# A change to a kernel

A Trainium2 kernel in Tile. Each change is traced through the code before it is run; then its result is given, and at the end why.

## The inputs

The reference program's inputs, by name, type and shape:

~~~text
x: float32 [8, 256, 128]
ctx_1024: float32 [8, 1601, 128]
mask_BxS2_bf0: bool [8, 1601]
g_xattn: float32 [1]
g_ffn: float32 [1]
L0_xattn_Wq: float32 [128, 1024]
L0_xattn_bq: float32 [1024]
L0_xattn_Wk: float32 [128, 1024]
L0_xattn_bk: float32 [1024]
L0_xattn_Wv: float32 [128, 1024]
L0_xattn_bv: float32 [1024]
L0_xattn_Wo: float32 [1024, 128]
L0_xattn_bo: float32 [128]
L0_ffn_W1: float32 [8, 128, 512]
L0_ffn_b1: float32 [8, 512]
L0_ffn_W2: float32 [8, 512, 128]
L0_ffn_b2: float32 [8, 128]
L0_ffn_Wr: float32 [128, 8]
L0_ffn_br: float32 [8]
~~~

## The kernel

This version passes the check below. Parts that the changes do not touch are left out, as marked.

~~~python
from contextlib import ExitStack
import concourse.bass as bass
import concourse.tile as tile
from concourse import mybir
from concourse.masks import make_identity
from concourse._compat import with_exitstack
F32 = mybir.dt.float32
BF16 = mybir.dt.bfloat16
U8 = mybir.dt.uint8
I32 = mybir.dt.int32
AF = mybir.ActivationFunctionType
ALU = mybir.AluOpType
AX = mybir.AxisListType
PSUM = bass.MemoryType.PSUM
P = 128
B, S, D = 8, 256, 128
SK = 1601
H, DK = 16, 64
E, FF = 8, 512
NPAIR = B // 2
NC = H // 2
NHC = FF // P
EPS = 1e-5
NEG = -1e30
NEG_ALL = -1e29
N = B * S
NT = N // P
NA = 5
NDYN = NT - NA - 1
NFULL = 12
# ... lines 31 to 33 left out
HB = P // 2
BLOCK = ((0, 1), (3, 2))
U0, K0, K1, U1, SW = 1, 2, 130, 386, 387
# ... lines 37 to 41 left out
):
    nc = tc.nc
    const = ctx.enter_context(tc.tile_pool(name="const", bufs=1))
    p1 = ctx.enter_context(tc.tile_pool(name="p1", bufs=1))
    p2 = ctx.enter_context(tc.tile_pool(name="p2", bufs=2))
    p4 = ctx.enter_context(tc.tile_pool(name="p4", bufs=4))
    p5 = ctx.enter_context(tc.tile_pool(name="p5", bufs=5))
    ps_s = ctx.enter_context(tc.tile_pool(name="ps_s", bufs=1, space=PSUM))
# ... lines 50 to 52 left out
    banks = [ps_s.tile([P, 2, 512], F32, tag=f"sc{b}", name=f"sc_{b}") for b in range(2)]
    def misc(name):
        return ps_m.tile([P, 512], F32, tag="misc", name=name)
    def free_order(ins, key):
        tc.declare_no_dep(ins.ins, group=key, reason="rows of their own")
        tc.add_to_no_dep_group(key, ins.ins)
    x_sb = [const.tile([P, 4, D], F32, name=f"x_{p}") for p in range(NPAIR)]
    NATT = NC + 4
    AT_C_SB = NATT * 512
    AT_W = AT_C_SB + NPAIR * 4 * D
    arena = const.tile([P, AT_W + 3 * H * DK], F32, name="arena")
    att = arena[:, 0:AT_C_SB]
    c_sb = [
        arena[:, AT_C_SB + p * 4 * D : AT_C_SB + (p + 1) * 4 * D].rearrange("p (t d) -> p t d", d=D)
        for p in range(NPAIR)
    ]
    def load_x(eng, p):
        for at, t, lo in ((slice(0, P), 0, 0), (slice(0, HB), 1, P + HB), (slice(HB, P), 1, P)):
            eng.dma_start(
                out=x_sb[p][at, t::2],
                in_=x[2 * p : 2 * p + 2, lo : lo + at.stop - at.start].rearrange("b q d -> q b d"),
            )
    def load_c(eng, p):
        for b in range(2):
            eng.dma_start(
                out=c_sb[p][:, 2 * b : 2 * b + 2], in_=cx[2 * p + b, 0:S, :].rearrange("(t p) d -> p t d", p=P)
# ... lines 79 to 86 left out
    mask_sb = const.tile([P, B, S], U8, name="mask_sb")
# ... lines 88 to 90 left out
    load_x(nc.sync, 0)
    load_c(nc.scalar, 0)
    for i, b_ in enumerate((bq, bk, bv)):
        nc.scalar.dma_start(out=brow[i * NC : (i + 1) * NC, :], in_=b_.rearrange("(c p) -> c p", p=P))
# ... lines 95 to 102 stand in the diff
    mhalf = const.tile([P, 4], F32, name="mhalf")
    nc.vector.memset(mhalf, -0.5)
    half = const.tile([P, 2], F32, name="half")
    nc.vector.memset(half, 0.5)
    warm = const.tile([P, 4], F32, name="warm")
    nc.scalar.activation(warm, mhalf, AF.Exp)
    ksum = rows[:, NT - B : NT, 0 : 2 * D]
    TAIL = SK % S
    def keys_at(lo):
        return cx[:, lo : lo + S, :].rearrange("b (p k) d -> p b (k d)", k=2)
    def add_keys(i):
        if i < SK // S - 1:
            nc.gpsimd.dma_start(out=ksum, in_=keys_at(i * S), accum_op=ALU.add)
        else:
            nc.gpsimd.dma_start(
                out=ksum[0:TAIL, :, 0:D], in_=cx[:, SK - TAIL : SK, :].rearrange("b p d -> p b d"), accum_op=ALU.add
            )
    load_x(nc.sync, 1)
    load_c(nc.sync, 1)
    nc.sync.dma_start(out=ksum, in_=keys_at(SK - TAIL - S))
    nc.sync.dma_start(out=wo_sb, in_=wo.rearrange("(c p) d -> p c d", p=P))
    nc.sync.dma_start(out=g_sb[:, 0:1], in_=g_x.partition_broadcast(P))
    nc.sync.dma_start(out=g_sb[:, 1:2], in_=g_f.partition_broadcast(P))
    for t in range(4):
        nc.sync.dma_start(out=br4[:, t * E : (t + 1) * E], in_=br.rearrange("(o e) -> o e", o=1))
    nc.sync.dma_start(out=bo_sb, in_=bo.partition_broadcast(P))
    nc.sync.dma_start(out=wr_sb, in_=wr)
    nc.sync.dma_start(out=b2_sb, in_=b2)
    for p in range(2, NPAIR):
        load_x(nc.sync, p)
        load_c(nc.sync, p)
    causal0 = [const.tile([P, HB * (u + 1)], BF16, name=f"causal0_{u}") for u in range(2)]
    causal1 = const.tile([P, S], BF16, name="causal1")
    for keys in (*causal0, causal1):
        nc.gpsimd.memset(keys, 0.0)
    def visible(keys, low, high):
        for part, first_key in ((keys, high - HB), (keys[0:HB], low)):
            if first_key == low:
                nc.gpsimd.memset(part, 0.0)
            nc.gpsimd.affine_select(
                out=part,
                in_=part,
                compare_op=ALU.is_ge,
                fill=NEG,
                base=first_key,
                pattern=[[-1, keys.shape[-1]]],
                channel_multiplier=1,
            )
    visible(causal0[0], 0, 0)
    visible(causal0[1], HB, HB)
    visible(causal1[:, P:S], HB, 0)
# ... lines 154 to 158 left out
    bias0 = [const.tile([P, B, K0 + HB * (u + 1)], BF16, name=f"bias0_{u}") for u in range(2)]
    bias = const.tile([P, B, S], BF16, name="bias")
    def keep_awake(n):
        ps = ps_t.tile([P, 512], F32, tag="pt", name="awake")
        for _ in range(n):
            nc.tensor.matmul(ps, lhsT=ones_bf, rhs=ones_bf[:, 0:1].to_broadcast([P, 512]), start=True, stop=True)
    def bias_vectors():
        bt_ps = misc("bt_ps")
        nc.tensor.transpose(bt_ps[:, 0:NB], brow, ident[0:NB, 0:NB])
        nc.vector.tensor_copy(bT, bt_ps[:, 0:NB])
        nc.vector.tensor_scalar(bqT, bT[:, 0:NC], 0.125, None, ALU.mult)
    def plain_constants():
        nc.vector.memset(ones_bf, 1.0)
        nc.vector.memset(ones, 1.0)
        for e in range(E):
            nc.vector.memset(rank[:, e : e + 1], float(E - e))
        nc.vector.memset(upto, 0.0)
        for e in range(E):
# ... lines 177 to 182 stand in the diff
        for b in range(2):
            nc.vector.memset(banks[b][:, :, U1 : U1 + 1], -NEG_ALL)
            nc.vector.memset(banks[b][0:HB, :, K0 + HB : K1], NEG)
# ... lines 186 to 206 stand in the diff
        nc.vector.tensor_scalar(bo_sb, bo_sb, tg[:, 0:1], None, ALU.mult)
        nc.scalar.activation(wo_sb, wo_sb, AF.Identity, scale=tg[:, 0:1])
    wrc = const.tile([P, E], F32, name="wrc")
    br_bc = const.tile([P, E], F32, name="br_bc")
    def router_constants():
        ps = misc("wr_ps")
        nc.tensor.matmul(ps[:, 0:E], lhsT=ones, rhs=wr_sb, start=True, stop=True)
        nc.tensor.matmul(ps[:, E : 2 * E], lhsT=ones[0:1, :], rhs=br4[:, 0:E], start=True, stop=True)
        nc.vector.scalar_tensor_tensor(wrc, ps[:, 0:E], -1.0 / D, wr_sb, ALU.mult, ALU.add)
        nc.vector.tensor_copy(br_bc, ps[:, E : 2 * E])
    def more_constants():
        nc.vector.tensor_copy(
            ws[:, :, FF + AT_B1 : FF + AT_B1 + NHC],
            bT[:, 3 * NC : 3 * NC + E * NHC].rearrange("p (e c) -> p e c", c=NHC),
        )
        nc.vector.tensor_scalar(rb1, bT[:, 3 * NC : 3 * NC + E * NHC], 0.0, None, ALU.max)
# ... lines 223 to 225 left out
    before = const.tile([P, P], BF16, name="before")
    def counted(name, shape, pattern, base=0, mult=0):
        i = const.tile([P, *shape], I32, name=f"{name}_i")
        f = const.tile([P, *shape], F32, name=name)
        made.append((i, f, pattern, base, mult))
        return i, f
    made = []
    _, first = counted("first", [E], [[N, E]])
    _, fills = counted("fills", [E, NFULL], [[0, E], [P, NFULL]], P)
    _, num_i = counted("num_i", [NDYN, E], [[1, NDYN], [0, E]])
    _, num_e = counted("num_e", [NDYN, E], [[0, NDYN], [1, E]])
    token_i, token = counted("token", [NT], [[P, NT]], 0, 1)
# ... lines 238 to 249 stand in the diff
        nc.vector.tensor_copy(rows[:, :, 2 * D : 2 * D + 1].bitcast(I32), token_i.unsqueeze(2))
    cb = [const.tile([P, E], F32, name=f"cb_{p}") for p in range(NPAIR + 1)]
    store = dram.tile([E * N, ROW], F32, name="store")
    out_rows = out.rearrange("b s d -> (b s) d")
# ... lines 254 to 260 stand in the diff
        fill(0)
        nc.sync.dma_start(out=ws[:, :, 0:FF], in_=w1.rearrange("e d f -> d e f"))
        for e in range(E):
            nc.sync.dma_start(
                out=ws[:, e, FF : 2 * FF].rearrange("p (c d) -> p c d", d=D),
                in_=w2[e].rearrange("(c p) d -> p c d", p=P),
            )
    def fill(i):
        n = E * N // (2 * P) // NFILL
        nc.sync.dma_start(out=by_part[:, n * i : n * (i + 1)], in_=blank.unsqueeze(1).to_broadcast([P, n, 2 * ROW]))
    def other(e):
        part = ws[:, e, FF + AT_C : FF + AT_C + D]
        pr = p1.tile([P, NHC, D], F32, tag="rest", name=f"pr_{e}")
        w = ws[:, e, FF : 2 * FF].rearrange("p (c d) -> p c d", d=D)
        r = rb1[:, e * NHC : (e + 1) * NHC].unsqueeze(2).to_broadcast([P, NHC, D])
        nc.gpsimd.tensor_tensor(pr, w, r, ALU.mult)
        nc.gpsimd.tensor_tensor(pr[:, 0:2], pr[:, 0:2], pr[:, 2:4], ALU.add)
        nc.gpsimd.tensor_tensor(part, pr[:, 0], pr[:, 1], ALU.add)
# ... lines 279 to 293 stand in the diff
            z = zero[:, e : e + 2]
            nc.gpsimd.tensor_tensor(z, total.unsqueeze(1).to_broadcast([P, 2, D]), z, ALU.subtract)
            nc.gpsimd.tensor_scalar(part[:, e : e + 2], z, tg[:, 1:2], None, ALU.mult)
            yield
    z0 = const.tile([B, D], F32, name="z0")
    z_rows = dram.tile([B, D], F32, name="z_rows")
    zb = const.tile([P, B, D], F32, name="zb")
    def join_keys():
        nc.gpsimd.tensor_tensor(ksum[:, :, 0:D], ksum[:, :, 0:D], ksum[:, :, D : 2 * D], ALU.add)
    def mean_value():
        cm_ps = misc("cm_ps")
        for b in range(B):
            nc.tensor.matmul(cm_ps[:, b : b + 1], lhsT=ksum[:, b, 0:D], rhs=ones[:, 0:1], start=True, stop=True)
        cm = const.tile([P, B], F32, name="cm")
        nc.vector.tensor_scalar(cm, cm_ps[:, 0:B], 1.0 / SK, None, ALU.mult)
        yield
        vm_ps = misc("vm_ps")
        for c in range(NC):
            nc.tensor.matmul(
                vm_ps[:, c * B : (c + 1) * B], lhsT=wv_sb[:, c * P : (c + 1) * P], rhs=cm, start=True, stop=True
            )
        vm = const.tile([P, NC, B], F32, name="vm")
        nc.vector.tensor_copy(vm.rearrange("p c b -> p (c b)"), vm_ps[:, 0 : NC * B])
        yield
        z_ps = misc("z_ps")
        for c in range(NC):
            nc.tensor.matmul(z_ps[0:B, 0:D], lhsT=vm[:, c], rhs=wo_sb[:, c], start=(c == 0), stop=(c == NC - 1))
        nc.vector.tensor_copy(z0, z_ps[0:B, 0:D])
        nc.sync.dma_start(out=z_rows, in_=z0)
        nc.sync.dma_start(out=zb, in_=z_rows.partition_broadcast(P))
        yield
    ln = {}
    def ln_stats(key, src, t):
        if t == 0:
            st = p2.tile([P, 4, 6], F32, tag="ln_st", name=f"st_{key}")
            mv = p2.tile([P, 4, 2], F32, tag="ln_mv", name=f"mv_{key}")
            ln[key] = st, mv
# ... lines 331 to 345 stand in the diff
            nc.scalar.activation(
                dst[:, t], src[:, t], AF.Identity, bias=shift[:, t : t + 1], scale=rstd[:, t : t + 1]
            )
    def transposed(dst, src, name):
        ps = misc(f"tr_{name}")
        for t in range(4):
            nc.tensor.transpose(ps[:, t * P : (t + 1) * P], src[:, t], ident)
        nc.vector.tensor_copy(dst, ps)
    xT, cT, qT, kT, vS, attT, umask = {}, {}, {}, {}, {}, {}, {}
    xn = {}
    def prologue_c(p):
        cT[p] = p2.tile([P, 512], F32, tag="cT", name=f"cT_{p}")
        transposed(cT[p], c_sb[p], f"c{p}")
    def prologue_apply(p):
        xn[p] = p1.tile([P, 4, D], F32, tag="xn", name=f"xn_{p}")
        ln_apply(f"x{p}", xn[p], x_sb[p])
    def prologue_x(p):
        xT[p] = p2.tile([P, 512], F32, tag="xT", name=f"xT_{p}")
        transposed(xT[p], xn.pop(p), f"x{p}")
    def add_bo(p):
        nc.gpsimd.tensor_tensor(x_sb[p], x_sb[p], bo_sb.unsqueeze(1).to_broadcast([P, 4, D]), ALU.add)
    NG = NC * NPAIR
    def query(g):
        p, c = g // NC, g % NC
        ps = misc(f"q_{g}")
        nc.tensor.matmul(ps, lhsT=wq_sb[:, c * P : (c + 1) * P], rhs=xT[p], start=True, stop=True)
        qT[g] = p2.tile([P, 512], F32, tag="qT", name=f"qT_{g}")
        nc.scalar.activation(qT[g], ps, AF.Identity, bias=bqT[:, c : c + 1], scale=0.125)
    def key(g):
        p, c = g // NC, g % NC
        ps = misc(f"k_{g}")
        nc.tensor.matmul(ps, lhsT=wk_sb[:, c * P : (c + 1) * P], rhs=cT[p], start=True, stop=True)
        kT[g] = p2.tile([P, 512], F32, tag="kT", name=f"kT_{g}")
        nc.scalar.activation(kT[g], ps, AF.Identity, bias=bT[:, NC + c : NC + c + 1])
    def value(n):
        h, t = n // 4, n % 4
        if t == 0:
            vS[h] = p2.tile([P, 4, 512], F32, tag="v", name=f"v_{h}")
# ... lines 384 to 390 left out
    def biases(g):
        for b in range(2):
            for u, keys in enumerate(bias0):
                for j in range(2):
                    r = slice(HB * j, HB * (j + 1))
                    nc.tensor.matmul(
                        banks[b][HB * u : HB * (u + 1), j, 0 : keys.shape[-1]],
                        lhsT=ident_bf[r, r],
                        rhs=keys[r, 2 * (g // NC) + b],
                        start=True,
                        stop=False,
                    )
    def scores(g, b):
        q, k, s = qT[g], kT[g], banks[b]
        for t, at in enumerate((K0, K1)):
            for u in range(2):
                n = HB * (BLOCK[t][u] + 1)
                for j in range(2):
                    r = slice(DK * j, DK * (j + 1))
                    lo = b * S + t * P + HB * u
                    nc.tensor.matmul(
                        s[HB * u : HB * (u + 1), j, at : at + n],
                        lhsT=q[r, lo : lo + HB],
                        rhs=k[r, b * S : b * S + n],
                        start=(t == 1),
                        stop=True,
                    )
        m = nmax[g, b] = p4.tile([P, 2, 2], F32, tag="nmax", name=f"nmax_{g}_{b}")
        nc.vector.tensor_reduce(m[:, 0], s[:, :, U0:K1], AX.X, ALU.max, negate=True)
        for j in range(2):
            nc.vector.tensor_tensor_reduce(
                out=s[:, j, K1:U1],
                in0=s[:, j, K1:U1],
                in1=bias[:, 2 * (g // NC) + b],
                scale=-1.0,
                scalar=-NEG_ALL,
                op0=ALU.add,
                op1=ALU.min,
                accum_out=m[:, 1, j : j + 1],
            )
    def exps(g, b, part=None):
        if part != 1:
            prob[g, b] = p5.tile([P, 2, SW], F32, tag="prob", name=f"prob_{g}_{b}")
            ssum[g, b] = p4.tile([P, 2, 2], F32, tag="ssum", name=f"ssum_{g}_{b}")
        s, m, pr, sm = banks[b], nmax[g, b], prob[g, b], ssum[g, b]
        for t, (lo, hi) in enumerate(((U0, K1), (K1, SW))):
            if part == 1 - t:
                continue
            for j in range(2):
                nc.scalar.activation(
                    pr[:, j, lo:hi],
                    s[:, j, lo:hi],
                    AF.Exp,
                    bias=m[:, t, j : j + 1],
                    scale=-1.0 if t else 1.0,
                    accum_out=sm[:, t, j : j + 1],
                )
        if part != 0:
            del nmax[g, b]
    def normalized(g, b):
        pr = prob[g, b]
        rs = p4.tile([P, 2, 2], F32, tag="rs", name=f"rs_{g}_{b}")
        nc.vector.reciprocal(rs, ssum.pop((g, b)))
        if g % NC == 0:
            p = g // NC
            if b == 0:
                umask[p] = p2.tile([P, 4], F32, tag="um", name=f"um_{p}")
            nc.gpsimd.tensor_copy(umask[p][:, 2 * b : 2 * b + 1], pr[:, 0, U0 : U0 + 1])
            nc.gpsimd.tensor_copy(umask[p][:, 2 * b + 1 : 2 * b + 2], pr[:, 0, U1 : U1 + 1])
        for t, (lo, hi) in enumerate(((K0, K1), (K1, U1))):
            r = rs[:, t].unsqueeze(2).to_broadcast([P, 2, hi - lo])
            nc.gpsimd.tensor_tensor(pr[:, :, lo:hi], pr[:, :, lo:hi], r, ALU.mult)
    def turn(g, i):
        b, j = i // 2, i % 2
        pr = prob[g, b]
        ps = ps_t.tile([P, 512], F32, tag="pt", name=f"pt_{g}_{i}")
        for n in range(3):
            nc.tensor.transpose(ps[:, n * P : (n + 1) * P], pr[:, j, K0 + n * P : K0 + (n + 1) * P], ident)
        pt = p5.tile([P, 3 * P], F32, tag="probT", name=f"probT_{g}_{i}")
        nc.vector.tensor_copy(pt, ps[:, 0 : 3 * P])
        probT[g, i] = pt
        if j == 1:
            prob.pop((g, b))
    def values_of(g, b, o):
        v, c = vS[g // 4], g % NC
        for n in range(2):
            for j in range(2):
                cols = slice((c % 4) * P + DK * j, (c % 4) * P + DK * (j + 1))
                nc.tensor.matmul(
                    o[DK * j : DK * (j + 1), n * P : S],
                    lhsT=v[:, 2 * b + n, cols],
                    rhs=probT[g, 2 * b + j][:, 0:S] if n == 0 else probT[g, 2 * b + j][:, S : S + P],
                    start=(n == 0),
                    stop=(n == 1),
                )
# ... lines 486 to 500 stand in the diff
                zb[:, 2 * p + b : 2 * p + b + 1].to_broadcast([P, 2, D]),
                umask[p][:, 2 * b : 2 * b + 2].unsqueeze(2).to_broadcast([P, 2, D]),
                ALU.mult,
            )
        nc.gpsimd.tensor_tensor(x_sb[p], x_sb[p], z, ALU.add)
    y_ps = {}
    def attention_out(p, ts):
        ps = y_ps[p] = misc(f"y_{p}_{ts[0]}")
# ... lines 509 to 517 left out
    def evict_out(p, ts):
        ps, n = y_ps.pop(p), len(ts)
        nc.vector.tensor_tensor(
# ... lines 521 to 523 left out
            ALU.add,
# ... lines 525 to 529 left out
    def norm2_turn(p):
        x2T[p] = p2.tile([P, 512], F32, tag="x2T", name=f"x2T_{p}")
        transposed(x2T[p], rows[:, 4 * p : 4 * p + 4, 0:D], f"y{p}")
    hot_of = {}
    def router(p):
        ps = misc(f"lg_{p}")
        lg, eq = [ps[:, k * 4 * E : (k + 1) * 4 * E].rearrange("p (t e) -> p t e", e=E) for k in range(2)]
        nc.tensor.matmul(ps[:, 0 : 4 * E], lhsT=ones[0:1, :], rhs=br4[0:1], start=True, stop=False)
        for t in range(4):
            nc.tensor.matmul(
                lg[:, t], lhsT=x2T[p][:, t * P : (t + 1) * P], rhs=wr_sb, start=False, stop=(t == 3)
            )
        hot_of[p] = choose(p, lg, eq, 4)
# ... lines 543 to 551 left out
    def places_of(name, hot, at, total, pos, start, end, n):
# ... lines 553 to 563 left out
        nc.vector.tensor_tensor(end, total, start, ALU.add)
        return posi
    def router_places(p):
        n_ps = misc(f"n_{p}")
        at = n_ps[:, 0 : 4 * E].rearrange("p (t e) -> p t e", e=E)
# ... lines 569 to 573 left out
    def scatter(n, place=None):
        p, t = n // 4, n % 4
        ins = nc.gpsimd.indirect_dma_start(
            out=store,
            out_offset=bass.IndirectOffsetOnAxis(ap=places[p][:, t : t + 1] if place is None else place, axis=0),
            in_=rows[:, n],
            in_offset=None,
            bounds_check=E * N - 1,
            oob_is_err=True,
        )
        free_order(ins, "store")
        if p == NPAIR - 1:
            tc.declare_no_dep(ins.ins, group="full", reason="full chunks have no row left for the last pair's tokens")
    class Half:
        def __init__(self, h, y, o, work):
            p = NPAIR - 1
            self.h, self.y, self.o, self.ts = h, y, o, (2 * h, 2 * h + 1)
            self.rows = rows[:, 4 * p + 2 * h : 4 * p + 2 * h + 2]
            self.tr = work[:, 0:S]
            self.lg, self.eq, self.n = [
                work[:, S + k * 2 * E : S + (k + 1) * 2 * E].rearrange("p (t e) -> p t e", e=E) for k in range(3)
            ]
            self.sum = work[:, S + 6 * E : S + 7 * E]
            self.pos = work[:, S + 7 * E : S + 7 * E + 2]
        def tile(self, name, *shape, dtype=F32):
# ... lines 599 to 605 stand in the diff
                    nc.tensor.matmul(
# ... lines 607 to 613 stand in the diff
            c, b = g % NC, self.h
            values_of(g, b, self.o)
            dst, bv_c = attT[g][:, b * S : (b + 1) * S], bT[:, 2 * NC + c : 2 * NC + c + 1]
            if engine is nc.vector:
                nc.vector.tensor_scalar(dst, self.o, bv_c, None, ALU.add)
            else:
                nc.scalar.activation(dst, self.o, AF.Identity, bias=bv_c)
        def statistics(self):
            nc.scalar.activation(
                self.rows[:, :, D : 2 * D], self.y.rearrange("p (t d) -> p t d", d=D), AF.Identity
            )
            st, mv = self.tile("st", 2, 6), self.tile("mv", 2, 2)
            for i in range(2):
# ... lines 627 to 633 stand in the diff
            self.xt = self.tile("xt", S)
            for i in range(2):
                nc.tensor.transpose(self.tr[:, i * P : (i + 1) * P], self.rows[:, i, D : 2 * D], ident)
# ... lines 637 to 642 left out
        def normalized(self):
            brs = self.tile("brs", 2, E)
            nc.vector.tensor_tensor(
                brs,
                br_bc.unsqueeze(1).to_broadcast([P, 2, E]),
                self.dev.unsqueeze(2).to_broadcast([P, 2, E]),
                ALU.mult,
            )
            rstd, shift = self.tile("rstd", 2), self.tile("shift", 2)
            nc.vector.reciprocal(rstd, self.dev)
            nc.vector.scalar_tensor_tensor(shift, self.mv[:, :, 0], -1.0, rstd, ALU.mult, ALU.mult)
            self.brs, self.rstd, self.shift = brs, rstd, shift
        def choice(self):
            nc.vector.tensor_tensor(self.lg, self.lg, self.brs, ALU.add)
            self.hot = choose(f"last{self.h}", self.lg, self.eq, 2)
        def apply(self):
            r = self.rows
            for i in range(2):
                nc.scalar.activation(
                    r[:, i, 0:D], r[:, i, D : 2 * D], AF.Identity,
                    bias=self.shift[:, i : i + 1], scale=self.rstd[:, i : i + 1],
# ... lines 664 to 671 stand in the diff
    def keep_weights():
        nc.sync.dma_start(out=later.rearrange("e p r -> p e r"), in_=ws)
    done = const.tile([P, E], F32, name="done")
    def owners(q, tag, m, n, add):
        t = lambda name, *shape: const.tile([P, *shape], F32, name=f"{name}_{tag}")
        tri, end, wide, whose, k = t("tri", E, E), t("end", E), t("wide", n, E), t("whose", n), t("k", n)
        q(nc.vector.tensor_tensor, tri, upto, m.unsqueeze(1).to_broadcast([P, E, E]), ALU.mult)
        q(nc.vector.tensor_reduce, end, tri, AX.X, ALU.add)
        q(nc.vector.tensor_tensor, wide, end.unsqueeze(1).to_broadcast([P, n, E]), num_i[:, 0:n], ALU.is_le)
        q(nc.vector.tensor_reduce, whose, wide, AX.X, ALU.add)
        q(nc.vector.tensor_scalar, whose, whose, float(E - 1), None, ALU.min)
        q(nc.vector.tensor_tensor, wide, num_e[:, 0:n], whose.unsqueeze(2).to_broadcast([P, n, E]), ALU.is_equal)
        q(nc.vector.tensor_tensor, end, m, end, ALU.subtract)
        from_ = end
        if add is not None:
            from_ = t("from", E)
            q(nc.vector.tensor_tensor, from_, end, add, ALU.add)
        q(nc.vector.tensor_tensor, wide, wide, from_.unsqueeze(1).to_broadcast([P, n, E]), ALU.mult)
        q(nc.vector.tensor_reduce, k, wide, AX.X, ALU.add)
        q(nc.vector.tensor_tensor, k, k, num_i[:, 0:n, 0], ALU.add)
        return whose, k, end
    def full_chunks(q, tag, n_of, op, n):
        m = const.tile([P, E], F32, name=f"m_{tag}")
        big = const.tile([P, E, n], F32, name=f"big_{tag}")
        q(nc.vector.tensor_tensor, big, n_of.unsqueeze(2).to_broadcast([P, E, n]), fills[:, :, 0:n], op)
        q(nc.vector.tensor_reduce, m, big, AX.X, ALU.add)
        return m
    def plan_full():
        steps = []
        q = lambda *step: steps.append(step)
        n = const.tile([P, E], F32, name="n_full")
        q(nc.vector.tensor_tensor, n, cb[NPAIR - 2], first, ALU.subtract)
        m = full_chunks(q, "full", n, ALU.is_ge, NFULL)
        whose, k, ahead = owners(q, "full", m, NA, None)
        at = const.tile([P, NA + E], F32, name="at_full")
        q(nc.vector.scalar_tensor_tensor, at[:, 0:NA], whose, float(NT), k, ALU.mult, ALU.add)
        q(nc.vector.scalar_tensor_tensor, done, ahead, float(NA), m, ALU.add, ALU.min)
        q(nc.vector.tensor_scalar, done, done, 0.0, None, ALU.max)
        q(nc.vector.scalar_tensor_tensor, at[:, NA:], first, 1.0 / P, done, ALU.mult, ALU.add)
        chunk_of["full"] = const.tile([P, NA + E], I32, name="load_full")
# ... lines 712 to 718 stand in the diff
        m = full_chunks(q, "rest", n, ALU.is_gt, NDYN)
        whose, k, _ = owners(q, "rest", m, NDYN, done)
        q(nc.vector.tensor_scalar, k, k, 1.0, None, ALU.add)
# ... lines 722 to 727 stand in the diff
    NW = arena.shape[1] // WROW
    W_FULL = NW - NA
    loaded, weights, xsT, hT, h_of, o_of, number = {}, {}, {}, {}, {}, {}, {}
    def fetch_number(i):
        plan, j = ("full", i) if i < NA + E else ("rest", i - NA - E)
        number[i] = nc.sync.value_load(chunk_of[plan][0:1, j : j + 1], min_val=0, max_val=E * NT - 1)
    def fetch_rows(i):
        r = loaded[i] = rows[:, i % NT]
        ins = nc.sync.dma_start(out=r, in_=chunks[bass.ds(number[i], 1)].rearrange("o p r -> (o p) r"))
        if i < NA:
            tc.add_to_no_dep_group("full", ins.ins)
    def fetch_weights(i):
        if NA <= i < NA + E:
            w = ws[:, i - NA]
        else:
            at = (W_FULL + i if i < NA else (i - NA - E) % NW) * WROW
            w = arena[:, at : at + WROW]
            nc.sync.dma_start(out=w, in_=later[bass.ds(number[i] // NT, 1)].rearrange("o p r -> (o p) r"))
        weights[i] = w[:, 0:FF], w[:, FF:WROW]
    def residual_rows(i, engine):
        r, v = loaded[i], weights[i][1]
        engine.tensor_tensor(r[:, D : 2 * D], r[:, D : 2 * D], v[:, AT_C : AT_C + D], ALU.add)
    def hidden_bank(i):
        if i < NA:
            return ps_t.tile([P, 512], F32, tag="pt", name=f"hs_{i}").unsqueeze(1)
        return ps_s.tile([P, 2, 512], F32, tag=f"sc{i % 2}", name=f"hs_{i}")
    def turned_rows(ids, beside=False):
        if not beside:
            ps = h_of[ids[0]] = hidden_bank(ids[0])
            ps = ps[:, 1]
        else:
            ps = ps_t.tile([P, 512], F32, tag="pt", name=f"xs_{ids[0]}")
        n = len(ids)
        t = p2.tile([P, 512], F32, tag="kT", name=f"xsT_{ids[0]}")
        for k, i in enumerate(ids):
            nc.tensor.transpose(ps[:, k * P : (k + 1) * P], loaded[i][:, 0:D], ident)
            xsT[i] = t[:, k * P : (k + 1) * P]
        nc.vector.tensor_copy(t[:, 0 : n * P], ps[:, 0 : n * P])
    def first_layer(i):
        w, x = weights[i][0], xsT.pop(i)
        if i not in h_of:
            h_of[i] = hidden_bank(i)
        for c in range(NHC):
            nc.tensor.matmul(
                h_of[i][:, 0, c * P : (c + 1) * P], lhsT=w[:, c * P : (c + 1) * P], rhs=x, start=True, stop=True
            )
    def hidden(i):
        ps, v = h_of.pop(i), weights[i][1]
        h = hT[i] = p2.tile([P, NHC, P], F32, tag="qT", name=f"h_{i}")
        for c in range(NHC):
            nc.scalar.activation(
                h[:, c], ps[:, 0, c * P : (c + 1) * P], AF.Relu, bias=v[:, AT_B1 + c : AT_B1 + c + 1]
            )
    def second_layer(i):
        w, h = weights[i][1], hT.pop(i)
        ps = o_of[i] = misc(f"ys_{i}")
        for c in range(NHC):
            nc.tensor.matmul(
                ps[:, 0:D],
                lhsT=h[:, c],
                rhs=w[:, c * D : (c + 1) * D],
                start=(c == 0),
                stop=(c == NHC - 1),
            )
    def sums(i):
        ps = o_of[i]
        o_of[i] = p1.tile([P, D], F32, tag="oa" if i < NA else "o", name=f"o_{i}", bufs=NA if i < NA else 4)
        nc.vector.scalar_tensor_tensor(
            o_of[i], ps[:, 0:D], tg[:, 1:2], loaded[i][:, D : 2 * D], ALU.mult, ALU.add
        )
    early_ids = const.tile([P, NA], I32, name="early_ids")
    def store_out(i):
        ins = nc.gpsimd.indirect_dma_start(
            out=out_rows,
            out_offset=bass.IndirectOffsetOnAxis(
                ap=early_ids[:, i : i + 1] if i < NA else loaded.pop(i)[:, 2 * D : 2 * D + 1].bitcast(I32), axis=0
            ),
            in_=o_of.pop(i),
            in_offset=None,
            bounds_check=N - 1,
            oob_is_err=False,
        )
        free_order(ins, "out")
# ... lines 811 to 858 stand in the diff
        b.out(1, 2)
        a.logits()
        b.attend(g, nc.vector)
        a.normalized()
        a.choice()
# ... lines 864 to 908 stand in the diff
            fetch_number(i)
        for i in own:
            fetch_rows(i)
            fetch_weights(i)
        for i in more[:NT - E]:
            fetch_number(i)
            fetch_rows(i)
            fetch_weights(i)
        turned_rows(own[:1])
        for i in range(NA, NCH + 1):
            if i < NCH:
                first_layer(i)
                hidden(i)
            if i + 1 < NCH:
                turned_rows([i + 1])
            if i < NCH:
                residual_rows(i, nc.vector)
            if i > NA:
                second_layer(i - 1)
                sums(i - 1)
                store_out(i - 1)
                k, early = divmod(i - NA - 1, 3)
                if early == 0 and k < NA:
                    apart()
                    store_out(k)
            j = i - 1 + NT - E
            if i > NA + E and j < NCH:
                fetch_number(j)
                fetch_rows(j)
                fetch_weights(j)
    def beside_copies(p, c):
        f, n = p - 1, p + 1
        if n < NPAIR and c < 4:
            ln_stats(f"x{n}", x_sb[n], c)
    def beside_scores(p, c):
        f, n = p - 1, p + 1
        outs = []
        if f >= 0:
            if p < NPAIR - 1:
# ... lines 948 to 954 left out
            if c == (7 if p < NPAIR - 1 else 5):
                norm2_turn(f)
        if n < NPAIR:
# ... lines 958 to 960 left out
                prologue_x(n)
        if outs:
            evict_out(f, outs)
# ... lines 964 to 969 stand in the diff
            router_places(0)
        if f == 2 and c == 0:
            router(1)
# ... lines 973 to 980 stand in the diff
            prologue_apply(p + 1)
        if p >= 1 and c == (6 if p < NPAIR - 1 else 4):
            norm2_apply(p - 1)
    with tc.manual_schedule():
# ... lines 985 to 990 stand in the diff
        prologue_apply(0)
        prologue_x(0)
        query(0)
        key(0)
# ... lines 995 to 1002 stand in the diff
        for g in range(NG):
            p, c = g // NC, g % NC
            old, new = g - 2 if g >= 2 else None, g + 1 if g + 1 < NG else None
# ... lines 1006 to 1012 left out
            if old is not None:
                turn(old, 0)
            if new is not None:
                query(new)
            if g == NC + 1:
# ... lines 1018 to 1026 stand in the diff
                exps(g - 1, 1, 1)
            if old is not None:
                turn(old, 2)
# ... lines 1030 to 1035 stand in the diff
                next(mean)
            beside_values(p, c)
            if old is not None:
                turn(old, 3)
            if g == 3:
                router_constants()
# ... lines 1042 to 1048 stand in the diff
                scores(g, 1)
# ... lines 1050 to 1077 stand in the diff
    "L0_xattn_Wq", "L0_xattn_bq", "L0_xattn_Wk", "L0_xattn_bk", "L0_xattn_Wv", "L0_xattn_bv",
    "L0_xattn_Wo", "L0_xattn_bo",
    "L0_ffn_W1", "L0_ffn_b1", "L0_ffn_W2", "L0_ffn_b2", "L0_ffn_Wr", "L0_ffn_br",
]
_OUTS = [((B, S, D), "float32")]
def kernel(**inputs):
# ... lines 1084 to 1089 left out
    arrays, args = {}, []
    for name in _INS:
        a = _np.ascontiguousarray(inputs[name])
        arrays[f"in_{name}_dram"] = a
        args.append(nc.dram_tensor(f"in_{name}_dram", a.shape, _mybir.dt.from_np(a.dtype), kind="ExternalInput").ap())
    for i, (shape, dtype) in enumerate(_OUTS):
        dt = _mybir.dt.from_np(_np.dtype(dtype))
        args.append(nc.dram_tensor(f"out_{i}_dram", shape, dt, kind="ExternalOutput").ap())
    with _tile.TileContext(nc) as tc:
        tile_gated_xattn_moe(tc, *args)
# ... lines 1100 to 1102 left out
~~~

## The check

Each version is built for the chip and then run in the instruction-level simulator with its race detector on. The run must end, and the outputs must be finite and agree with the reference within bounds. A version can fail by a data race, a semaphore race, a deadlock, NaN or inf, wrong values, a read of memory that it has not written, or a refusal by the build. The simulator fills memory that was never written with NaN and refuses most reads of bytes that still belong to an earlier tile. Tile gives a tile its slot at its first write; tiles of one tag take their slots in the order in which the code first writes them, while other ready work may be reordered; a deadlock over slots is found when the kernel is built.

## Change 1, to the kernel above

~~~diff
--- before.py
+++ after.py
@@ -95,8 +95,9 @@
     nc.scalar.dma_start(out=brow[24:56, :], in_=b1.rearrange("e (c p) -> (e c) p", p=P))
     nc.sync.dma_start(out=wq_sb, in_=wq)
     nc.sync.dma_start(out=wk_sb, in_=wk)
-    nc.sync.dma_start(out=mask_sb, in_=mask[:, 0:S].partition_broadcast(P))
+    nc.sync.dma_start(out=mask_sb[:, 0:2], in_=mask[0:2, 0:S].partition_broadcast(P))
     nc.sync.dma_start(out=wv_sb, in_=wv)
+    nc.sync.dma_start(out=mask_sb[:, 2:B], in_=mask[2:B, 0:S].partition_broadcast(P))
     rows = const.tile([P, NT, ROW], F32, name="rows")
     ident = const.tile([P, P], F32, name="ident")
     make_identity(nc, ident)
@@ -177,6 +178,7 @@
             nc.vector.memset(upto[:, e, 0 : e + 1], 1.0)
         nc.vector.memset(rows[:, :, 2 * D + 1 : ROW], 0.0)
         nc.vector.tensor_copy(ident_bf, ident)
+        nc.gpsimd.memset(bias[HB:P, :, 3 * HB : S], NEG)
         for keys in bias0:
             nc.vector.memset(keys[:, :, 0:1], 0.0)
             nc.vector.memset(keys[:, :, U0 : U0 + 1], NEG_ALL)
@@ -186,21 +188,21 @@
             nc.vector.memset(banks[b][HB:P, :, K1 + 3 * HB : U1], -NEG / 2)
     def mask_bias(p):
         b = slice(2 * p, 2 * p + 2)
-        for out, keys in (
-            (bias0[0][:, b, K0:], causal0[0]),
-            (bias0[1][:, b, K0:], causal0[1]),
-            (bias[:, b], causal1),
+        for part, out, keys, lo in (
+            (slice(0, P), bias0[0][:, b, K0:], causal0[0], 0),
+            (slice(0, P), bias0[1][:, b, K0:], causal0[1], 0),
+            (slice(0, P), bias[:, b, 0 : 3 * HB], causal1[:, 0 : 3 * HB], 0),
+            (slice(0, HB), bias[:, b, 3 * HB : S], causal1[:, 3 * HB : S], 3 * HB),
         ):
             n = keys.shape[-1]
             nc.vector.scalar_tensor_tensor(
-                out=out,
-                in0=mask_sb[:, b, 0:n],
+                out=out[part],
+                in0=mask_sb[part, b, lo : lo + n],
                 scalar=NEG,
-                in1=keys.unsqueeze(1).to_broadcast([P, 2, n]),
+                in1=keys[part].unsqueeze(1).to_broadcast([part.stop - part.start, 2, n]),
                 op0=ALU.mult,
                 op1=ALU.add,
             )
-        nc.gpsimd.memset(bias[HB:P, b, 3 * HB : S], NEG)
     def gates():
         nc.scalar.activation(tg, g_sb, AF.Tanh)
     def scaled():
@@ -238,12 +240,15 @@
     upto = const.tile([P, E, E], F32, name="upto")
     blank = const.tile([P, 2 * ROW], F32, name="blank")
     def routing_constants():
+        nc.gpsimd.memset(blank, 0.0)
         nc.gpsimd.memset(before, 1.0)
         nc.gpsimd.affine_select(
             out=before, in_=before, compare_op=ALU.is_gt, fill=0.0, base=0, pattern=[[1, P]], channel_multiplier=-1
         )
         for i, f, pattern, base, mult in made:
             nc.gpsimd.iota(i, pattern=pattern, base=base, channel_multiplier=mult)
+    def routing_casts():
+        for i, f, *_ in made:
             nc.vector.tensor_copy(f, i)
         for at, odd, d in ((slice(0, HB), slice(1, NT, 2), HB), (slice(HB, P), slice(1, NT, 2), -HB)):
             nc.vector.tensor_scalar(token_i[at, odd], token[at, odd], float(d), None, ALU.add)
@@ -254,7 +259,6 @@
     by_part = store.rearrange("(p g r) c -> p g (r c)", p=P, r=2)
     NFILL = 16
     def experts_weights():
-        nc.gpsimd.memset(blank, 0.0)
         for r in range(2):
             at = r * ROW + 2 * D
             nc.gpsimd.memset(blank[:, at : at + 1].bitcast(I32), 2 * N)
@@ -279,15 +283,19 @@
     def others():
         part = ws[:, :, FF + AT_C : FF + AT_C + D]
         zero = p1.tile([P, E, D], F32, tag="rest", name="zero")
+        total = const.tile([P, D], F32, name="total")
         for h in range(2):
             ps = misc(f"zero_{h}")
             nc.tensor.matmul(ps, lhsT=ones, rhs=part[:, 4 * h : 4 * h + 4], start=True, stop=True)
             nc.vector.tensor_copy(zero[:, 4 * h : 4 * h + 4].rearrange("p e d -> p (e d)"), ps)
-        yield
+            yield
+        for k in range(0, D, 32):
+            nc.vector.tensor_reduce(
+                total[:, k : k + 32], zero[:, :, k : k + 32].rearrange("p e d -> p d e"), AX.X, ALU.add
+            )
+            yield
         all_ps = misc("all_ps")
         nc.tensor.matmul(all_ps[:, 0:D], lhsT=ones[0:E, :], rhs=b2_sb, start=True, stop=True)
-        total = const.tile([P, D], F32, name="total")
-        nc.vector.tensor_reduce(total, zero.rearrange("p e d -> p d e"), AX.X, ALU.add)
         nc.vector.tensor_tensor(total, all_ps[:, 0:D], total, ALU.add)
         yield
         for e in range(0, E, 2):
@@ -331,15 +339,16 @@
         st, mv = ln[key][:2]
         nc.vector.bn_stats(st[:, t], src[:, t])
         nc.vector.bn_aggr(mv[:, t], st[:, t])
-        if t == 3:
-            ve = p2.tile([P, 4], F32, tag="ln_ve", name=f"ve_{key}")
-            nc.gpsimd.tensor_scalar(ve, mv[:, :, 1], EPS, None, ALU.add)
-            rstd = p2.tile([P, 4], F32, tag="ln_rs", name=f"rs_{key}")
-            nc.gpsimd.tensor_tensor(rstd, ve, mhalf, ALU.pow)
-            shift = p2.tile([P, 4], F32, tag="ln_sh", name=f"sh_{key}")
-            nc.gpsimd.tensor_scalar(shift, mv[:, :, 0], -1.0, None, ALU.mult)
-            nc.gpsimd.tensor_tensor(shift, shift, rstd, ALU.mult)
-            ln[key] = shift, rstd
+    def ln_scales(key):
+        mv = ln[key][1]
+        ve = p2.tile([P, 4], F32, tag="ln_ve", name=f"ve_{key}")
+        nc.gpsimd.tensor_scalar(ve, mv[:, :, 1], EPS, None, ALU.add)
+        rstd = p2.tile([P, 4], F32, tag="ln_rs", name=f"rs_{key}")
+        nc.gpsimd.tensor_tensor(rstd, ve, mhalf, ALU.pow)
+        shift = p2.tile([P, 4], F32, tag="ln_sh", name=f"sh_{key}")
+        nc.gpsimd.tensor_scalar(shift, mv[:, :, 0], -1.0, None, ALU.mult)
+        nc.gpsimd.tensor_tensor(shift, shift, rstd, ALU.mult)
+        ln[key] = shift, rstd
     def ln_apply(key, dst, src):
         shift, rstd = ln.pop(key)
         for t in range(4):
@@ -486,15 +495,15 @@
         for i in (2 * b, 2 * b + 1):
             probT.pop((g, i))
         attT[g] = att[:, g % NATT * 512 : (g % NATT + 1) * 512]
-    def values(g):
+    def values(g, o=None):
         c = g % NC
-        o = misc(f"o_{g}")
+        o = misc(f"o_{g}") if o is None else o
         for b in range(2):
             values_of(g, b, o[:, b * S : (b + 1) * S])
         nc.vector.tensor_scalar(attT[g], o, bT[:, 2 * NC + c : 2 * NC + c + 1], None, ALU.add)
     x2T = {}
     def residual(p):
-        z = p1.tile([P, 4, D], F32, tag="rest", name=f"z_{p}")
+        z = p1.tile([P, 4, D], F32, tag="xn", name=f"z_{p}")
         for b in range(2):
             nc.gpsimd.tensor_tensor(
                 z[:, 2 * b : 2 * b + 2],
@@ -599,7 +608,7 @@
             return const.tile([P, *shape], dtype, name=f"{name}_last{self.h}")
         def residual(self):
             x = x_sb[NPAIR - 1][:, self.ts[0] : self.ts[1] + 1].rearrange("p t d -> p (t d)")
-            nc.tensor.matmul(self.y, lhsT=ident, rhs=x, start=True, stop=False)
+            nc.tensor.matmul(self.y, lhsT=ident, rhs=x, start=False, stop=False)
         def out(self, *cs):
             for c in cs:
                 for i, t in enumerate(self.ts):
@@ -607,7 +616,7 @@
                         self.y[:, i * D : (i + 1) * D],
                         lhsT=attT[NG - NC + c][:, t * P : (t + 1) * P],
                         rhs=wo_sb[:, c],
-                        start=False,
+                        start=(c == 0 and i == 0),
                         stop=(c == NC - 1 and i == 1),
                     )
         def attend(self, g, engine):
@@ -627,7 +636,9 @@
                 nc.vector.bn_stats(st[:, i], self.y[:, i * D : (i + 1) * D])
             for i in range(2):
                 nc.vector.bn_aggr(mv[:, i], st[:, i])
-            self.mv, ve, self.dev = mv, self.tile("ve", 2), self.tile("dev", 2)
+            self.mv = mv
+        def deviation(self):
+            mv, ve, self.dev = self.mv, self.tile("ve", 2), self.tile("dev", 2)
             nc.gpsimd.tensor_scalar(ve, mv[:, :, 1], EPS, None, ALU.add)
             nc.gpsimd.tensor_tensor(self.dev, ve, half, ALU.pow)
         def turned(self):
@@ -664,8 +675,8 @@
                 )
         def places(self, start, end):
             places[NPAIR - 1, self.h] = places_of(f"last{self.h}", self.hot, self.n, self.sum, self.pos, start, end, 2)
-        def scatter(self):
-            for i in range(2):
+        def scatter(self, *which):
+            for i in which:
                 scatter(4 * (NPAIR - 1) + self.ts[i], places[NPAIR - 1, self.h][:, i : i + 1])
                 apart()
     later = dram.tile([E, P, WROW], F32, name="later")
@@ -712,7 +723,8 @@
         q(nc.vector.tensor_copy, chunk_of["full"], at)
         return steps
     def plan_rest():
-        q = lambda f, *args: f(*args)
+        steps = []
+        q = lambda *step: steps.append(step)
         n = const.tile([P, E], F32, name="n_rest")
         q(nc.vector.tensor_tensor, n, cb[NPAIR], first, ALU.subtract)
         q(nc.vector.scalar_tensor_tensor, n, done, -float(P), n, ALU.mult, ALU.add)
@@ -722,6 +734,7 @@
         q(nc.vector.scalar_tensor_tensor, k, whose, float(NT), k, ALU.mult, ALU.add)
         chunk_of["rest"] = const.tile([P, NDYN], I32, name="load_rest")
         q(nc.vector.tensor_copy, chunk_of["rest"], k)
+        return steps
     chunk_of = {}
     chunks = store.rearrange("(c p) r -> c p r", p=P)
     NCH = NA + E + NDYN
@@ -811,48 +824,47 @@
     def apart():
         nc.gpsimd.memset(warm[:, 0:1], 0.0)
     def fetch_full():
+        weights_behind = {1: (0,), 4: (1, 2, 3, 4)}
         for i in range(NA):
             fetch_number(i)
             fetch_rows(i)
-        for i in range(NA):
-            fetch_weights(i)
-    def last_turns():
+            for k in weights_behind.get(i, ()):
+                fetch_weights(k)
+    def last_turns(a):
         g, l = NG - 2, NG - 1
-        a = Half(0, misc("y_last0")[:, 0:S], misc("o_last0")[:, 0:S], banks[1][:, 0])
-        b = Half(1, banks[0][:, 1, 0:S], banks[0][:, 0, 0:S], banks[1][:, 1])
+        b = Half(1, misc("y_last1")[:, 0:S], banks[0][:, 1, 0:S], banks[1][:, 1])
         steps = plan_full()
         def plan(n):
             for _ in range(min(n, len(steps))):
                 f, *args = steps.pop(0)
                 f(*args)
-        scatter(8)
         normalized(l, 0)
+        plan(4)
         turn(g, 0)
         turn(g, 1)
         exps(l, 1)
-        scatter(9)
+        scatter(10)
         normalized(l, 1)
-        for n in (10, 11):
-            scatter(n)
-            apart()
+        scatter(11)
+        apart()
         a.residual()
-        a.out(*range(NC - 3))
-        plan(4)
+        a.out(NC - 4)
+        plan(5)
         turn(l, 0)
         turn(l, 1)
         a.attend(g, nc.scalar)
-        plan(5)
+        plan(len(steps))
+        fetch_full()
         a.out(NC - 3)
         turn(g, 2)
         turn(g, 3)
         a.attend(l, nc.scalar)
-        plan(len(steps))
-        fetch_full()
         a.out(NC - 2)
+        b.out(0)
         b.residual()
-        b.out(0)
         a.out(NC - 1)
         a.statistics()
+        a.deviation()
         turn(l, 2)
         turn(l, 3)
         a.turned()
@@ -864,45 +876,49 @@
         b.out(3)
         b.attend(l, nc.scalar)
         a.apply()
+        b.out(4, 5)
         a.places(cb[NPAIR - 2], cb[NPAIR - 1])
-        a.scatter()
-        b.out(4, 5, 6, 7)
+        a.scatter(0)
+        b.out(6, 7)
         return a, b
     def last_routing(a, b):
         e = range(NA)
+        steps = []
+        plan = lambda n: [f(*args) for f, *args in [steps.pop(0) for _ in range(min(n, len(steps)))]]
         b.statistics()
+        b.deviation()
+        a.scatter(1)
         turned_rows(e[:2], True)
         b.turned()
-        turned_rows(e[2:], True)
         b.logits()
         b.normalized()
         b.choice()
         first_layer(e[0])
+        hidden(e[0])
+        turned_rows(e[2:], True)
         b.apply()
-        hidden(e[0])
+        first_layer(e[1])
         b.places(cb[NPAIR - 1], cb[NPAIR])
-        first_layer(e[1])
         hidden(e[1])
         second_layer(e[0])
         for i in e[:2]:
             residual_rows(i, nc.gpsimd)
+        b.scatter(0, 1)
         nc.gpsimd.tensor_copy(early_ids, rows[:, 0:NA, 2 * D : 2 * D + 1].rearrange("p i o -> p (i o)").bitcast(I32))
-        b.scatter()
         for i in e[2:]:
             residual_rows(i, nc.gpsimd)
+        steps += plan_rest()
         sums(e[0])
-        first_layer(e[2])
-        hidden(e[2])
-        second_layer(e[1])
-        sums(e[1])
-        plan_rest()
-        for i in e[3:]:
+        for i in e[2:]:
             first_layer(i)
             hidden(i)
+            plan(5)
             second_layer(i - 1)
             sums(i - 1)
+        plan(5)
         second_layer(e[-1])
         sums(e[-1])
+        plan(len(steps))
     def experts():
         own, more = range(NA, NA + E), range(NA + E, NCH)
         for i in own:
@@ -964,6 +980,7 @@
             if outs[-1] == 3:
                 for t in outs:
                     norm2_stats(f, t)
+                ln_scales(f"y{f}")
         if f == 1 and c == 0:
             router(0)
         if f == 1 and c == 1:
@@ -973,8 +990,6 @@
         if f == 2 and c == 1:
             router_places(1)
         if f == 2 and c == 6:
-            router(2)
-        if f == 2 and c == 7:
             router_places(2)
     def beside_values(p, c):
         if p + 1 < NPAIR and c == 4:
@@ -985,6 +1000,7 @@
         plain_constants()
         for t in range(4):
             ln_stats("x0", x_sb[0], t)
+        ln_scales("x0")
         keep_awake(22)
         bias_vectors()
         prologue_c(0)
@@ -995,8 +1011,11 @@
         mask_bias(0)
         value(0)
         value(1)
+        biases(0)
+        scores(0, 0)
+        exps(0, 0)
+        scores(0, 1)
         routing_constants()
-        more_constants()
         for p in range(1, NPAIR):
             mask_bias(p)
         mean, rest_of = mean_value(), others()
@@ -1018,9 +1037,14 @@
                 next(mean)
             if old is not None:
                 turn(old, 1)
+            if g == NG - 1:
+                o_old = misc(f"o_{old}")
+                a = Half(0, misc("y_last0")[:, 0:S], banks[0][:, 0, 0:S], banks[1][:, 0])
+                a.out(*range(NC - 4))
             if 1 <= g <= NG:
                 exps(g - 1, 1, 0)
-            beside_copies(p, c)
+            if g > 0:
+                beside_copies(p, c)
             if new is not None:
                 key(new)
             if 1 <= g <= NG:
@@ -1030,6 +1054,18 @@
             if 1 <= g <= NG:
                 for b in range(2):
                     normalized(g - 1, b)
+            if 1 <= g < SK // S:
+                add_keys(g)
+            if g == SK // S - 1:
+                experts_weights()
+            if p + 1 < NPAIR and c == 3:
+                ln_scales(f"x{p + 1}")
+            if p < NPAIR and c == 4:
+                add_bo(p)
+            if g == NC:
+                join_keys()
+            if 2 * NC + 5 <= g < 2 * NC + 8:
+                next(rest_of)
             if g + 2 < NG:
                 value(g + 2)
             if g == NC + 1:
@@ -1042,7 +1078,11 @@
             if g == 2:
                 scaled()
             beside_scores(p, c)
-            if g < NG:
+            if g == 0:
+                beside_copies(p, c)
+                routing_casts()
+                more_constants()
+            if g > 0:
                 biases(g)
                 scores(g, 0)
                 exps(g, 0)
@@ -1050,28 +1090,24 @@
             if g == NC:
                 next(mean)
             if old is not None:
-                values(old)
-            if g < SK // S:
+                values(old, o_old if g == NG - 1 else None)
+            if g == NG - 3:
+                router(2)
+            if g == 0:
                 add_keys(g)
-            if g == SK // S - 1:
-                experts_weights()
             if NC + 4 <= g < NC + 4 + E:
                 other(g - NC - 4)
-            if NC + 4 + E <= g < NC + 10 + E:
+            if NC + 4 + E <= g < NC + 12 + E:
                 next(rest_of)
-            if g == NC + 11 + E:
+            if g == NC + 12 + E:
                 keep_weights()
-            if p < NPAIR and c == 3:
-                add_bo(p)
-            if g == NC - 1:
-                join_keys()
             if 20 <= g < 24:
                 scatter(g - 20)
-            if 26 <= g < 30:
-                scatter(g - 22)
             if g == NG - 2:
                 residual(NPAIR - 1)
-        last_routing(*last_turns())
+            if 26 <= g:
+                scatter(g - 22)
+        last_routing(*last_turns(a))
         experts()
 _INS = [
     "x", "ctx_1024", "mask_BxS2_bf0", "g_xattn", "g_ffn",
~~~

### Trace

1. The diff in order.
 - The mask DMA is split into `mask_sb[:, 0:2]` and `[:, 2:B]`.
 - The NEG memset of `bias[HB:P, :, 3*HB:S]` moves into `plain_constants`, and `mask_bias` gets four parts.
 - `routing_casts` is split off; the `blank` memset moves to `routing_constants`.
 - `others` gets more yields.
 - `ln_scales` is split off `ln_stats`.
 - `values` takes an `o`; `z` moves from tag "rest" to "xn".
 - In `Half`, the start flag moves from `residual` to `out(0)`; `deviation` is split off; `scatter` takes indices.
 - `plan_rest` returns steps; `fetch_full` interleaves weight loads.
 - `last_turns` and `last_routing` are reordered, with other banks for y and o.
 - `router(2)` runs earlier. The prologue runs `biases(0)` through `scores(0, 1)` before the loop. In the loop, `add_keys`, `experts_weights`, `add_bo`, `join_keys`, `rest_of`, `keep_weights` and the scatters change places.

2. Mask and bias. The two DMAs cover rows 0:2 and 2:8, so every byte of `mask_sb` has a writer. For pair 0, b is 0:2. Part three writes `bias[:, b, 0:192]` on 128 partitions, part four writes 192:256 on partitions 0:64, and the memset gives partitions 64:128 columns 192:256. That is all of [128, 256]. The part-four operands are out [64,2,64], `mask_sb[0:64, b, 192:256]`, and keys [64,64] broadcast to [64,2,64]. These agree, and all lie in SBUF starting at partition 0. The old code overwrote that corner with NEG as well, so the values are equal.

3. First scores. Does `scores(0, 0)` before the loop have its inputs? `query(0)`, `key(0)` and `mask_bias(0)` stand above it, and the bank memsets are in `plain_constants`. In the loop, `if g > 0` skips `biases`, `scores(g, 0)`, `exps(g, 0)` and `scores(g, 1)`, so nothing runs twice. At g=1, `exps(0, 1, 0)` finds `nmax[0, 1]`. Closed.

4. Constants. `blank` is zeroed by `routing_constants` before the loop; `experts_weights` at g=5 writes the ids and then calls `fill(0)`. The iota tiles are cast at g=0 in `routing_casts`. Their readers outside `routing_casts` are `router_places(0)`, at g=17, and the plans. `more_constants` at g=0 precedes `other(0)` at g=12, the reader of `rb1`, and the `ws` weight DMAs touch other columns. Closed.

5. Layer norm. `ln_stats("x1", ..., t)` runs at c=0..3; at c=3 `beside_copies` precedes `ln_scales("x1")`, and `prologue_apply(1)` comes at c=4. At g=0 the stats run late but in the same trip. For x0, `ln_scales` follows the four stats. For the y keys, `ln_scales(f"y{f}")` runs when `outs[-1] == 3`. The body of `norm2_stats` is left out; its key can only be inferred from that call. No other `ln_mv` tile is first written between the x1 stats at c=3 and `ln_scales`.

6. Keys. `add_keys(0)` runs at the end of g=0, then 1..5 once each, since SK//S = 6. `join_keys` in the middle of g=8 comes before `next(mean)` at the end of g=8, and tracked dependencies order the DMA accumulates with it. `add_bo(0)` at g=4 comes after `scaled()` at g=2.

7. Yield count in `others`: 2 for h, 4 for k (0, 32, 64, 96), 1 for all_ps, 4 for e, making 11. Calls: g=20..27 gives 8 and the early ones at g=21, 22, 23 give 3, also 11. No StopIteration arises and the last part of `ws` is written by g=27. `keep_weights` is at NC+12+E = 28. `total` is fully written in four slices before it is read.

8. Tag "rest" and "xn". `zero` now lives from g=20 to 27 in a one-slot tag. `z_2` would meet it there, but `z` is now in "xn". Does `z` meet `xn_p`? `xn_{p+1}` is live from c=4 to `prologue_x`. `residual(3)` at g=30 meets no `xn`, since n < NPAIR fails in the last pair. The calls for pairs 0..2 stand in left-out lines, so this stays an unseen spot. Both shapes are [P,4,D], so no bytes are added.

9. PSUM flags. `a.out(0..3)` at g=31: i=0, c=0 has start=True. The Trainium skill's PSUM page says this clears the whole bank's bits over the written quadrants, leaving data alone. i=1 then finds clear bits and overwrites columns 128:256. `residual` with start=False and 256 columns adds everywhere. For b the order is `b.out(0)`, then `b.residual()`, also right. Each c appears once: a has 0-3, 4, 5, 6, 7; b has 0, 1-2, 3, 4-5, 6-7.

10. Are `attT` inputs ready? At g=31, `attT[24..27]` come from `values` at g=26..29. `a.out(4)` needs `attT[28]` (g=30), `a.out(5)` needs `attT[29]` (g=31), `a.out(6)` follows `a.attend(30)` and `a.out(7)` follows `a.attend(31)`. Good.

11. Misc slots. The old code held `y_last0` and `o_last0` together, so at least two slots exist. At g=31 the first writes are `y_last0`, then `o_29` in `values`, which is then evicted; `y_last1` takes that slot. `misc("o_29")` is called before `y_last0` but written after; the slot comes at the first write. Between them stands no other misc write. `ys_0` comes after `b.statistics`, so both y tiles can be released by then. No cycle.

12. Banks. `a.o` is `banks[0][:, 0]` and `b.o` is `banks[0][:, 1]`, first written after `exps(31, 0)`. The work areas in `banks[1]` are first written in `turned`, after `exps(31, 1)`. These are slices of tracked tiles, so the ordering waits exist.

13. Router and scatter. `norm2_turn(2)` at g=29 in `beside_scores`, `router(2)` later in g=29, `router_places(2)` at g=30, then `scatter(8)` at the end of g=30. 4..9 go at g=26..31, 10 and 11 in `last_turns`, 12 through `a.scatter(0)`, 13 through `a.scatter(1)`, 14 and 15 through b. All 16 occur once. `fetch_full` follows scatter 11; only pair 3 is exempt from "full". Its full chunks count `cb[2]`, the rows of pairs 0..2.

14. Plans. In `fetch_full`, i=1 loads weights 0 and i=4 loads 1..4; each `number[k]` exists. All `plan_full` steps are drained before it. `plan_rest` has 2+2+11+3 = 18 steps; three `plan(5)`, one more, then the remainder (none left) drain them in order before `experts`. `b.places`, which writes `cb[4]`, precedes. `hidden(0)`, `hidden(1)`, `second_layer(0)`, `hidden(2)` fit the two qT slots.

15. Forecast. Nothing followed to a failure. The riskiest new access is the accumulation opened by `out(0)` in a shared bank before `residual`; it closes with `start=(c == 0 and i == 0)` and the bank-wide clear. The remaining doubt is the unseen place of `residual(f)` against the "xn" slot, where a clash would show as a build deadlock. A pass is expected.

Verdict before the run: it passes the check (chance of passing: 84 in 100).

### Result

The version passed the check. It also gave the right result on a Trainium2 chip.

## Why change 1 passed

A near version deadlocked:

~~~text
DeadlockException: Deadlock detected!
Tile z_2_3288 (needed by I-3289, InstTensorTensor from kernel.py::508) is waiting for a slot of tag 'rest' of pool 'p1' (bufs=1); all of that tag's slots are held by zero_2693.
If the tiles on a line above must be live at the same time, raise bufs= for their tag or give some of them another tag.
  line 1134, in kernel: with _tile.TileContext(nc) as tc:
~~~

From that version to this one:

~~~diff
--- before.py
+++ after.py
@@ -504,5 +504,5 @@
     x2T = {}
     def residual(p):
-        z = p1.tile([P, 4, D], F32, tag="rest", name=f"z_{p}")
+        z = p1.tile([P, 4, D], F32, tag="xn", name=f"z_{p}")
         for b in range(2):
             nc.gpsimd.tensor_tensor(
~~~

`others()` first writes `zero`, tag "rest", at g=20. Its 11 yields are taken by 8 calls at g=20..27 and 3 extra ones at g=21..23. The last quarter, which reads `zero[:, e : e + 2]`, therefore runs at g=27. In the code before the change there were 6 yields, ending at g=25. The longer lifetime is the easiest place to break.

The near version kept `z` in tag "rest". Its message names `z_2_3288` waiting for a slot of tag 'rest' (bufs=1), all held by `zero_2693`. That build output and Tile's slot rule decide the case. The call `residual(2)` is in left-out lines; likely it stands before the last `next(rest_of)`, so the write of `z_2` waits for a release that comes only from reads placed after it under `tc.manual_schedule()`.

Here `tag="xn"` takes every `z` away from `zero`. The other user of "xn" is `prologue_apply`, called before the loop for pair 0 and inside it at c=4 only for a next pair, so pair 3 has no `xn` tile left when `z_2` is written. For `z_0` and `z_1`, whose calls are not printed, the passing build shows that the shared slot is free in time. Both kinds of tile are `[P, 4, D]`, so the slot does not grow.

The trace in hindsight. The forecast was right. Step 8 decided it: `zero` live from g=20 to 27 in a one-slot tag, `z_2` due to meet it there, and the move to "xn" closing that. The yield count of 11, the 18 steps of `plan_rest` and the 16 scatters recount as written. Step 15 ranked the PSUM accumulation as riskiest and kept the "xn" slot as its open doubt; the successful build settles that doubt. Step 5 rested on the left-out body of `norm2_stats`, step 8 on the unseen `residual` calls, and step 11 inferred at least two "misc" slots from the old code and could not see every `attention_out` call at the end; the build settles the slot question for these too.

To carry over. When a generator's work is split into more yields, recount the trips from the first write to the last read of each one-slot tile it holds, and check every other tile of that tag whose first write falls in between.
